# A change to a kernel

A Trainium2 kernel in raw Bass. Each change is traced through the code before it is run; then its result is given, and at the end why.

## The inputs

From the reference program:

~~~python
kernel_name = 'mk_cond_resid_d4_seqx_r8_f3dd64'
~~~

The reference program's inputs, by name, type and shape:

~~~text
x: float32 [32, 32, 128]
condB_zX: float32 [32]
condB_zY: float32 [32]
condB_zR: float32 [32]
itok_B_0_7: int32 [32]
itok_B_0_2: int32 [32]
L1_cond_weight: float32 [8, 128, 128]
L1_cond_bias: float32 [8, 128]
L2_cond_wi: float32 [512, 128]
L2_cond_wo: float32 [128, 512]
L2_cond_common_wi_a: float32 [16, 128]
L2_cond_common_wi_b: float32 [512, 16]
L2_cond_common_wo_a: float32 [16, 512]
L2_cond_common_wo_b: float32 [128, 16]
L2_cond_experts_wi_a: float32 [8, 16, 128]
L2_cond_experts_wi_b: float32 [8, 512, 16]
L2_cond_experts_wo_a: float32 [8, 16, 512]
L2_cond_experts_wo_b: float32 [8, 128, 16]
L3_cond_W1: float32 [128, 32]
L3_cond_b1: float32 [32]
L3_cond_v: float32 [32]
~~~

## The kernel

This version passes the check below.

~~~python
import concourse.bass as bass
from concourse import mybir
from contextlib import ExitStack
F32 = mybir.dt.float32
F32R = mybir.dt.float32r
I32 = mybir.dt.int32
ALU = mybir.AluOpType
ACT = mybir.ActivationFunctionType
AX = mybir.AxisListType
B, S, D = 32, 32, 128
E, R, F, A = 8, 16, 512, 32
P = 128
Q = P // S
G = B // Q
NC = 2
GC = G // NC
T = GC * P
NU = 4
GU = G // NU
BU = B // NU
TU = T * NC // NU
K = F // P
ROWS = 32
HELP = 3
WORD = 8
ALPHA = 2.0
NEG = -1e30
def columns(**widths):
    at, out = 0, {}
    for name, n in widths.items():
        out[name] = slice(at, at + n)
        at += n
    return out, at
PARTS = [(0, BU), (BU, BU), (2 * BU, 2 * BU)]
WARM = 7
IDS, N_IDS = columns(subject=B, mask=G, power=B)
FIRST, N_FIRST = columns(zX=B, zY=B, zR=B, row=1, expert=1, second=D)
SUBJECT, N_SUBJECT = columns(w=E * D, ident=P)
COMMON, N_COMMON = columns(wi_a=D, wi_b=F, wo_a=F, wo_b=D, bias=D)
W_IN, N_IN = columns(a=E * R, base=F)
W_OUT, N_OUT = columns(base=K * D, a=K * E * R, b=D)
POOL, N_POOL = columns(w1=A, v=P, b1=1, penalty=3 * S, count=3)
SEMAPHORES = [
    "d_x0", "d_ids", "d_common", "d_x1", "d_wout", "d_pool", "res_ready", "d_out", "grow_ready", "rest_ready",
    "x1_ready", "x1b_ready", "et_zeroed", "d_first", "centre_ready", "d_win", "a1h_ready", "a1l_ready",
    "bias_ready", "d_bin", "b1h_ready", "b1l_ready", "a2h_ready", "a2l_ready", "type_ready", "pen_part_ready",
    "pen_sum_ready", "pen_ready", "wb_ready", "y_done", "y_ready", "x2_ready", "x2h_ready", "low_ready",
    "lowh_ready", "hid_done", "hh_ready", "attn_done", "attn_ready", "x3n_done", "x3n_ready", "sd_ready",
    "e_ready", "d_wsub", "warm_ready", "words_ready", "wi_ready", "wih_ready", "wo_ready", "woh_ready",
    "near_ready", "along_ready", "second_done", "across_ready", "react_ready", "sums_ready", "yt_done",
    "x2l_ready", "low_done", "lowl_ready", "hl_ready", "mid_done", "mid_ready", "out_done", "x3_ready",
    "score_done", "smax_ready", "et_ready", "esum_ready", "den_ready", "rden_ready", "pooled_done",
    "zeros_ready", "centre_t_ready", "prod_ready", "hot_ready", "wi_done", "bias_done", "expert_ready", "wb_helped",
    "wil_ready", "wo_done", "wol_ready", "cnt_part_ready", "cnt_sum_ready", "cnt_ready",
]
def program(nc, ids, first, x_t, w_subject, common, w_in, b_in, w_out, pool_in, out):
    with ExitStack() as ctx:
        def sb(name, shape, dt=F32):
            return ctx.enter_context(nc.sbuf_tensor(name, shape, dt))
        def sem(name):
            return ctx.enter_context(nc.semaphore(name))
        ids_sb = sb("ids_sb", [P, N_IDS], I32)
        first_sb = sb("first_sb", [P, N_FIRST])
        x = sb("x", [P, B, S])
        wsub = sb("wsub", [P, N_SUBJECT])
        com = sb("com", [ROWS, N_COMMON])
        win = sb("win", [P, N_IN])
        bin_ = sb("bin_", [P, F])
        wout = sb("wout", [P, N_OUT])
        pin = sb("pin", [P, N_POOL])
        ident = wsub[:, SUBJECT["ident"]]
        zX, zY, zR = (first_sb[:, FIRST[n]] for n in ("zX", "zY", "zR"))
        warm = sb("warm", [P, 1])
        warmed = sb("warmed", [P, 1])
        zeros = sb("zeros", [P, T])
        centre_t = sb("centre_t", [P, B])
        centre = sb("centre", [P, B])
        near = sb("near", [P, B, S])
        along = sb("along", [P, B, S])
        grow = sb("grow", [P, B, S])
        rest = sb("rest", [P, B, S])
        react = sb("react", [P, B, S])
        across = sb("across", [P, B, S])
        sums = sb("sums", [P, B, S])
        x1 = sb("x1", [P, B, S])
        prod = sb("prod", [1, B])
        words = sb("words", [1, B // WORD], I32)
        hot = sb("hot", [ROWS, B])
        expert = sb("expert", [P, B])
        bias = sb("bias", [P, B])
        wb = sb("wb", [P, B, D])
        x1b = sb("x1b", [P, B, S])
        y = sb("y", [P, G, D])
        x2 = sb("x2", [P, NC * T])
        x2h = sb("x2h", [P, NC * T], F32R)
        x2l = sb("x2l", [P, NC * T], F32R)
        a1h, a1l = sb("a1h", [P, E * R], F32R), sb("a1l", [P, E * R], F32R)
        b1h, b1l = sb("b1h", [P, F], F32R), sb("b1l", [P, F], F32R)
        wi, wih, wil = sb("wi", [P, F]), sb("wih", [P, F], F32R), sb("wil", [P, F], F32R)
        wo, woh, wol = sb("wo", [P, K * D]), sb("woh", [P, K * D], F32R), sb("wol", [P, K * D], F32R)
        a2h, a2l = sb("a2h", [P, K * E * R], F32R), sb("a2l", [P, K * E * R], F32R)
        low, lowh, lowl = sb("low", [P, NC * T]), sb("lowh", [P, NC * T], F32R), sb("lowl", [P, NC * T], F32R)
        hh, hl = sb("hh", [P, NC, K, T], F32R), sb("hl", [P, NC, K, T], F32R)
        mid = sb("mid", [P, NC * T])
        x3 = sb("x3", [P, NC * T])
        is_type = sb("is_type", [P, 2, G])
        pen_part = sb("pen_part", [P, 2, G, S])
        pen_sum = sb("pen_sum", [P, G, S])
        pen = sb("pen", [P, G, S])
        cnt_part = sb("cnt_part", [P, 2, G])
        cnt_sum = sb("cnt_sum", [P, G])
        cnt = sb("cnt", [P, G])
        attn = sb("attn", [P, G, S])
        smax = sb("smax", [P, G])
        sd = sb("sd", [P, G, S])
        e = sb("e", [P, G, S])
        esum = sb("esum", [P, G])
        den = sb("den", [P, G])
        rden = sb("rden", [P, G])
        et = sb("et", [P, G, Q, S])
        x3n = sb("x3n", [P, G, D])
        res = sb("res", [P, G, D])
        bank = [ctx.enter_context(nc.psum_tensor(f"bank{i}", [P, T], F32)) for i in range(8)]
        PS_DIFF = [bank[0], bank[1], bank[5]]
        PS_YT = [bank[0], bank[1], bank[0], bank[1]]
        PS_Y = [bank[2], bank[3], bank[3], bank[3]]
        PS_HID = [bank[i] for i in (4, 2, 5, 1, 4, 2, 5, 4)]
        PS_LOW = [bank[6], bank[3]]
        PS_WARM, PS_WI, PS_WO, PS_BIAS = bank[5], bank[4], bank[7], bank[6]
        STEPS = [dict(g0=0, n=GC, out=bank[7], mid=bank[6], attn=bank[0], turn=bank[1], score=bank[3], pool=bank[2]),
                 dict(g0=GC, n=GC // 2, out=bank[7], mid=bank[6], attn=bank[0], turn=bank[1], score=bank[5],
                      pool=bank[0]),
                 dict(g0=GC + GC // 2, n=GC // 2, out=bank[4], mid=bank[2], attn=bank[3], turn=bank[6], score=bank[7],
                      pool=bank[3])]
        s = {n: sem(n) for n in SEMAPHORES}
        block = ctx.enter_context(nc.Block())
        def bcast(ap, axis, shape):
            return ap.unsqueeze(axis).to_broadcast(shape)
        def over_batch(ap):
            return bcast(ap, 2, [P, ap.shape[1], S])
        def by_batch(ap):
            return ap.rearrange("p (b s) -> p b s", s=S)
        def f32(ap):
            return ap.bitcast(F32)
        def batches(u):
            return slice(BU * u, BU * (u + 1))
        def part(i):
            return slice(PARTS[i][0], PARTS[i][0] + PARTS[i][1])
        def tokens(u):
            return slice(TU * u, TU * (u + 1))
        def tiles(step):
            return slice(step["g0"], step["g0"] + step["n"])
        def step_tokens(step):
            return slice(P * step["g0"], P * (step["g0"] + step["n"]))
        def load_words(engine, w0, w1):
            engine.wait_ge(s["words_ready"], 1)
            return nc.values_load_multi_w_load_instructions(
                words[0:1, w0:w1], engines=(engine.engine,), min_val=0, max_val=(E ** WORD - 1) * D)[1]
        def place(engine, word, b):
            return engine.snap((word >> (3 * (b % WORD))) & ((E - 1) * D))
        @block.sync
        def _(sp):
            sp.dma_start(ids_sb[:], ids).then_inc(s["d_ids"], 16)
            sp.dma_start(x[:, 0:B // 2], by_batch(x_t[:, 0:T])).then_inc(s["d_x0"], 16)
            sp.dma_start(com[:], common).then_inc(s["d_common"], 16)
            sp.dma_start(win[:], w_in).then_inc(s["d_win"], 16)
            sp.dma_start(bin_[:], b_in).then_inc(s["d_bin"], 16)
            sp.dma_start(x[:, B // 2:B], by_batch(x_t[:, T:2 * T])).then_inc(s["d_x1"], 16)
            sp.dma_start(wout[:], w_out).then_inc(s["d_wout"], 16)
            sp.dma_start(pin[:], pool_in).then_inc(s["d_pool"], 16)
            for n, step in enumerate(STEPS):
                sp.wait_ge(s["res_ready"], step["g0"] + step["n"])
                sp.dma_start(out[:, tiles(step)], res[:, tiles(step)]).then_inc(s["d_out"], 16)
            sp.wait_ge(s["d_out"], 16 * len(STEPS))
        @block.gpsimd
        def _(pool):
            def rate(i):
                bs = part(i)
                pool.tensor_tensor(grow[:, bs], x[:, bs], over_batch(zR[:, bs]), ALU.mult).then_inc(s["grow_ready"], 1)
                pool.wait_ge(s["grow_ready"], i + 1)
                pool.tensor_tensor(rest[:, bs], over_batch(centre[:, bs]), grow[:, bs], ALU.subtract)\
                    .then_inc(s["rest_ready"], 1)
            def add_bias(i):
                bs = part(i)
                pool.wait_ge(s["x1_ready"], i + 1)
                pool.tensor_tensor(x1b[:, bs], x1[:, bs], over_batch(bias[:, bs]), ALU.add).then_inc(s["x1b_ready"], 1)
            pool.memset(et[:], 0.0).then_inc(s["et_zeroed"], 1)
            (word,) = load_words(pool, 1, 2)
            helped = [(b, place(pool, word, b)) for b in range(2 * BU - HELP, 2 * BU)]
            pool.wait_ge(s["d_first"], 16)
            pool.wait_ge(s["centre_ready"], 1)
            pool.wait_ge(s["d_x0"], 16)
            rate(0)
            rate(1)
            pool.wait_ge(s["d_wsub"], 16)
            for b, at in helped:
                last = pool.tensor_copy(wb[:, b], wsub[:, bass.ds(at, D)])
            last.then_inc(s["wb_helped"], 1)
            pool.wait_ge(s["bias_ready"], 1)
            add_bias(0)
            add_bias(1)
            pool.wait_ge(s["d_win"], 16)
            pool.wait_ge(s["a1h_ready"], 1)
            pool.tensor_tensor(a1l[:], win[:, W_IN["a"]], f32(a1h[:]), ALU.subtract).then_inc(s["a1l_ready"], 1)
            pool.wait_ge(s["wih_ready"], 1)
            pool.tensor_tensor(wil[:], wi[:], f32(wih[:]), ALU.subtract).then_inc(s["wil_ready"], 1)
            pool.wait_ge(s["d_x1"], 16)
            rate(2)
            pool.wait_ge(s["d_bin"], 16)
            pool.wait_ge(s["b1h_ready"], 1)
            pool.tensor_tensor(b1l[:], bin_[:], f32(b1h[:]), ALU.subtract).then_inc(s["b1l_ready"], 1)
            pool.wait_ge(s["d_wout"], 16)
            pool.wait_ge(s["a2h_ready"], 1)
            pool.tensor_tensor(a2l[:], wout[:, W_OUT["a"]], f32(a2h[:]), ALU.subtract).then_inc(s["a2l_ready"], 1)
            pool.wait_ge(s["woh_ready"], 1)
            pool.tensor_tensor(wol[:], wo[:], f32(woh[:]), ALU.subtract).then_inc(s["wol_ready"], 1)
            add_bias(2)
            pool.wait_ge(s["type_ready"], 2)
            pool.wait_ge(s["d_pool"], 16)
            penalty = pin[:, POOL["penalty"]].rearrange("p (k l) -> p k l", k=3)
            for k in range(2):
                pool.tensor_tensor(pen_part[:, k], bcast(penalty[:, k + 1], 1, [P, G, S]),
                                   bcast(is_type[:, k], 2, [P, G, S]), ALU.mult).then_inc(s["pen_part_ready"], 1)
            pool.wait_ge(s["pen_part_ready"], 2)
            pool.tensor_tensor(pen_sum[:], pen_part[:, 0], pen_part[:, 1], ALU.add).then_inc(s["pen_sum_ready"], 1)
            pool.wait_ge(s["pen_sum_ready"], 1)
            pool.tensor_tensor(pen[:], pen_sum[:], bcast(penalty[:, 0], 1, [P, G, S]), ALU.add)\
                .then_inc(s["pen_ready"], 1)
        @block.scalar
        def _(act):
            def gather(b0, b1):
                for b in range(b0, b1):
                    at = place(act, loaded[b // WORD], b)
                    act.copy(wb[:, b], wsub[:, bass.ds(at, D)]).then_inc(s["wb_ready"], 1)
            def copy_y(u):
                act.wait_ge(s["y_done"], u + 1)
                act.copy(y[:, GU * u:GU * (u + 1)], PS_Y[u][:, 0:TU].rearrange("p (g d) -> p g d", g=GU))\
                    .then_inc(s["y_ready"], 1)
            def split_x2(u):
                act.wait_ge(s["x2_ready"], u + 1)
                act.copy(x2h[:, tokens(u)], x2[:, tokens(u)]).then_inc(s["x2h_ready"], 1)
            def split_low(c):
                act.wait_ge(s["low_ready"], c + 1)
                act.copy(lowh[:, T * c:T * (c + 1)], low[:, T * c:T * (c + 1)]).then_inc(s["lowh_ready"], 1)
            def relu(c, k):
                act.wait_ge(s["hid_done"], K * c + k + 1)
                act.activation(hh[:, c, k], PS_HID[K * c + k][:], ACT.Relu).then_inc(s["hh_ready"], 1)
            def tanh(n):
                step = STEPS[n]
                act.wait_ge(s["attn_done"], n + 1)
                act.activation(attn[:, tiles(step)].rearrange("p g l -> p (g l)"), step["attn"][:, 0:S * step["n"]],
                               ACT.Tanh, bias=pin[:, POOL["b1"]]).then_inc(s["attn_ready"], 1)
            def copy_x3n(n):
                step = STEPS[n]
                act.wait_ge(s["x3n_done"], n + 1)
                act.copy(x3n[:, tiles(step)], step["turn"][:, 0:P * step["n"]].rearrange("p (g d) -> p g d", d=D))\
                    .then_inc(s["x3n_ready"], 1)
            def exp(n):
                act.wait_ge(s["sd_ready"], n + 1)
                act.activation(e[:, tiles(STEPS[n])], sd[:, tiles(STEPS[n])], ACT.Exp).then_inc(s["e_ready"], 1)
            act.dma_start(first_sb[:], first).then_inc(s["d_first"], 16)
            act.dma_start(wsub[:], w_subject).then_inc(s["d_wsub"], 16)
            act.wait_ge(s["warm_ready"], 1)
            act.activation(warmed[:], warm[:], ACT.Tanh)
            loaded = load_words(act, 0, NU)
            act.wait_ge(s["d_wsub"], 16)
            gather(0, 2 * BU - HELP)
            copy_y(0)
            act.wait_ge(s["d_win"], 16)
            act.copy(a1h[:], win[:, W_IN["a"]]).then_inc(s["a1h_ready"], 1)
            act.wait_ge(s["wi_ready"], 1)
            act.copy(wih[:], wi[:]).then_inc(s["wih_ready"], 1)
            copy_y(1)
            split_x2(0)
            act.wait_ge(s["d_bin"], 16)
            act.copy(b1h[:], bin_[:]).then_inc(s["b1h_ready"], 1)
            split_x2(1)
            gather(2 * BU, 2 * BU + 3)
            act.wait_ge(s["d_wout"], 16)
            act.copy(a2h[:], wout[:, W_OUT["a"]]).then_inc(s["a2h_ready"], 1)
            act.wait_ge(s["wo_ready"], 1)
            act.copy(woh[:], wo[:]).then_inc(s["woh_ready"], 1)
            split_low(0)
            gather(2 * BU + 3, 3 * BU)
            relu(0, 0)
            relu(0, 1)
            gather(3 * BU, 3 * BU + 4)
            relu(0, 2)
            copy_y(2)
            relu(0, 3)
            gather(3 * BU + 4, 4 * BU)
            split_x2(2)
            copy_y(3)
            split_x2(3)
            split_low(1)
            relu(1, 0)
            relu(1, 1)
            act.wait_ge(s["d_pool"], 16)
            tanh(0)
            relu(1, 2)
            copy_x3n(0)
            relu(1, 3)
            exp(0)
            tanh(1)
            copy_x3n(1)
            exp(1)
            tanh(2)
            copy_x3n(2)
            exp(2)
        @block.vector
        def _(dve):
            def along_sequence(i):
                neighbours(i)
                scale_neighbours(i)
            def neighbours(i):
                bs = part(i)
                dve.tensor_tensor(near[:, bs, 1:S - 1], x[:, bs, 0:S - 2], x[:, bs, 2:S], ALU.add)\
                    .then_inc(s["near_ready"], 1)
                dve.tensor_scalar(near[:, bs, 0:S:S - 1], x[:, bs, 1:S - 1:S - 3], 2.0, None, ALU.mult)\
                    .then_inc(s["near_ready"], 1)
            def scale_neighbours(i):
                bs = part(i)
                dve.wait_ge(s["near_ready"], 2 * (i + 1))
                dve.tensor_tensor(along[:, bs], near[:, bs], over_batch(zY[:, bs]), ALU.mult)\
                    .then_inc(s["along_ready"], 1)
            def scale_second(i):
                bs = part(i)
                dve.wait_ge(s["second_done"], i + 1)
                dve.tensor_tensor(across[:, bs], by_batch(PS_DIFF[i][:, 0:S * PARTS[i][1]]), over_batch(zX[:, bs]),
                                  ALU.mult).then_inc(s["across_ready"], 1)
            def diffuse(i):
                bs = part(i)
                dve.wait_ge(s["rest_ready"], i + 1)
                dve.tensor_tensor(react[:, bs], rest[:, bs], x[:, bs], ALU.mult).then_inc(s["react_ready"], 1)
                dve.wait_ge(s["along_ready"], i + 1)
                dve.wait_ge(s["across_ready"], i + 1)
                dve.tensor_tensor(sums[:, bs], along[:, bs], across[:, bs], ALU.add).then_inc(s["sums_ready"], 1)
                dve.wait_ge(s["sums_ready"], i + 1)
                dve.wait_ge(s["react_ready"], i + 1)
                dve.tensor_tensor(x1[:, bs], sums[:, bs], react[:, bs], ALU.add).then_inc(s["x1_ready"], 1)
            def add_x2(u):
                dve.wait_ge(s["yt_done"], u + 1)
                dve.wait_ge(s["x1b_ready"], min(u, 2) + 1)
                dve.tensor_tensor(by_batch(x2[:, tokens(u)]), by_batch(PS_YT[u][:, 0:TU]), x1b[:, batches(u)], ALU.add)\
                    .then_inc(s["x2_ready"], 1)
            def split_x2(u):
                ts = tokens(u)
                dve.wait_ge(s["x2h_ready"], u + 1)
                dve.tensor_tensor(x2l[:, ts], x2[:, ts], f32(x2h[:, ts]), ALU.subtract).then_inc(s["x2l_ready"], 1)
            def pick_low(c):
                bs = slice(B // NC * c, B // NC * (c + 1))
                dve.wait_ge(s["low_done"], c + 1)
                dve.tensor_tensor(by_batch(low[:, T * c:T * (c + 1)]), by_batch(PS_LOW[c][:]), over_batch(expert[:, bs]),
                                  ALU.mult).then_inc(s["low_ready"], 1)
            def split_low(c):
                ts = slice(T * c, T * (c + 1))
                dve.wait_ge(s["lowh_ready"], c + 1)
                dve.tensor_tensor(lowl[:, ts], low[:, ts], f32(lowh[:, ts]), ALU.subtract).then_inc(s["lowl_ready"], 1)
            def relu_rest(c, k):
                dve.wait_ge(s["hh_ready"], K * c + k + 1)
                dve.scalar_tensor_tensor(out=hl[:, c, k], in0=PS_HID[K * c + k][:], scalar=0.0,
                                         in1=f32(hh[:, c, k]), op0=ALU.max, op1=ALU.subtract).then_inc(s["hl_ready"], 1)
            def pick_mid(n):
                step = STEPS[n]
                bs = slice(Q * step["g0"], Q * (step["g0"] + step["n"]))
                dve.wait_ge(s["mid_done"], n + 1)
                dve.tensor_tensor(by_batch(mid[:, step_tokens(step)]), by_batch(step["mid"][:, 0:P * step["n"]]),
                                  over_batch(expert[:, bs]), ALU.mult).then_inc(s["mid_ready"], 1)
            def add_x3(n):
                step = STEPS[n]
                ts = step_tokens(step)
                dve.wait_ge(s["out_done"], n + 1)
                dve.tensor_tensor(x3[:, ts], step["out"][:, 0:P * step["n"]], x2[:, ts], ALU.add)\
                    .then_inc(s["x3_ready"], 1)
            def softmax(n):
                step = STEPS[n]
                gs, w = tiles(step), step["n"]
                masked = step["score"][:, 0:S * w].rearrange("p (g l) -> p g l", g=w)
                dve.wait_ge(s["score_done"], n + 1)
                dve.tensor_reduce(smax[:, gs], masked, AX.X, ALU.max).then_inc(s["smax_ready"], 1)
                dve.wait_ge(s["smax_ready"], n + 1)
                dve.tensor_tensor(sd[:, gs], masked, bcast(smax[:, gs], 2, [P, w, S]), ALU.subtract)\
                    .then_inc(s["sd_ready"], 1)
            def turn(n):
                gs = tiles(STEPS[n])
                dve.wait_ge(s["e_ready"], n + 1)
                for q in range(Q):
                    qs = slice(S * q, S * (q + 1))
                    last = dve.transpose(et[qs, gs, q, :], e[qs, gs])
                last.then_inc(s["et_ready"], 1)
                dve.tensor_reduce(esum[:, gs], e[:, gs], AX.X, ALU.add).then_inc(s["esum_ready"], 1)
                dve.wait_ge(s["esum_ready"], n + 1)
                dve.tensor_tensor(den[:, gs], esum[:, gs], cnt[:, gs], ALU.mult).then_inc(s["den_ready"], 1)
                dve.wait_ge(s["den_ready"], n + 1)
                dve.reciprocal(rden[:, gs], den[:, gs]).then_inc(s["rden_ready"], 1)
            def finish(n):
                step = STEPS[n]
                dve.wait_ge(s["rden_ready"], n + 1)
                dve.wait_ge(s["pooled_done"], step["g0"] + step["n"])
                dve.wait_ge(s["x3n_ready"], n + 1)
                for i in range(step["n"]):
                    g = step["g0"] + i
                    dve.scalar_tensor_tensor(out=res[:, g], in0=step["pool"][:, P * i:P * (i + 1)],
                                             scalar=rden[:, g:g + 1], in1=x3n[:, g], op0=ALU.mult,
                                             op1=ALU.add).then_inc(s["res_ready"], 1)
            dve.memset(zeros[:], 0.0).then_inc(s["zeros_ready"], 1)
            dve.memset(warm[:], 0.0).then_inc(s["warm_ready"], 1)
            dve.wait_ge(s["d_ids"], 16)
            dve.tensor_tensor(prod[:], ids_sb[0:1, IDS["subject"]], ids_sb[0:1, IDS["power"]], ALU.mult)\
                .then_inc(s["prod_ready"], 1)
            dve.wait_ge(s["prod_ready"], 1)
            with nc.allow_low_precision(reason="multiples of D below 2 ** 24 of it are exact in float32"):
                dve.tensor_reduce(words[:], prod[:].rearrange("p (w k) -> p w k", k=WORD), AX.X, ALU.add)\
                    .then_inc(s["words_ready"], 1)
            dve.wait_ge(s["d_first"], 16)
            dve.tensor_scalar(hot[:], ids_sb[0:ROWS, IDS["subject"]], first_sb[0:ROWS, FIRST["row"]], None, ALU.is_equal)\
                .then_inc(s["hot_ready"], 1)
            dve.scalar_tensor_tensor(out=centre_t[:], in0=zY, scalar=-2.0, in1=zR, op0=ALU.mult, op1=ALU.add)\
                .then_inc(s["centre_t_ready"], 1)
            dve.wait_ge(s["centre_t_ready"], 1)
            dve.tensor_scalar(centre[:], centre_t[:], 1.0, None, ALU.add).then_inc(s["centre_ready"], 1)
            dve.wait_ge(s["d_x0"], 16)
            along_sequence(0)
            neighbours(1)
            scale_second(0)
            diffuse(0)
            dve.wait_ge(s["bias_done"], 1)
            dve.tensor_copy(bias[:], PS_BIAS[:, 0:B]).then_inc(s["bias_ready"], 1)
            scale_neighbours(1)
            scale_second(1)
            diffuse(1)
            dve.wait_ge(s["wi_done"], 1)
            dve.wait_ge(s["d_win"], 16)
            dve.scalar_tensor_tensor(out=wi[:], in0=PS_WI[:], scalar=ALPHA, in1=win[:, W_IN["base"]],
                                     op0=ALU.mult, op1=ALU.add).then_inc(s["wi_ready"], 1)
            dve.wait_ge(s["d_x1"], 16)
            neighbours(2)
            dve.tensor_scalar(expert[:], ids_sb[:, IDS["subject"]], first_sb[:, FIRST["expert"]], ALPHA, ALU.is_equal,
                              ALU.mult).then_inc(s["expert_ready"], 1)
            add_x2(0)
            add_x2(1)
            split_x2(0)
            split_x2(1)
            dve.wait_ge(s["wo_done"], 1)
            dve.wait_ge(s["d_wout"], 16)
            dve.scalar_tensor_tensor(out=wo[:], in0=PS_WO[:], scalar=ALPHA, in1=wout[:, W_OUT["base"]],
                                     op0=ALU.mult, op1=ALU.add).then_inc(s["wo_ready"], 1)
            scale_second(2)
            dve.wait_ge(s["expert_ready"], 1)
            pick_low(0)
            scale_neighbours(2)
            split_low(0)
            diffuse(2)
            relu_rest(0, 0)
            for k in range(2):
                dve.tensor_scalar(is_type[:, k], ids_sb[:, IDS["mask"]], float(k), None, ALU.is_equal)\
                    .then_inc(s["type_ready"], 1)
            relu_rest(0, 1)
            relu_rest(0, 2)
            add_x2(2)
            relu_rest(0, 3)
            split_x2(2)
            add_x2(3)
            split_x2(3)
            count = pin[:, POOL["count"]]
            dve.wait_ge(s["d_pool"], 16)
            dve.wait_ge(s["type_ready"], 2)
            for k in range(2):
                dve.tensor_scalar(cnt_part[:, k], is_type[:, k], count[:, k + 1:k + 2], None, ALU.mult)\
                    .then_inc(s["cnt_part_ready"], 1)
            dve.wait_ge(s["cnt_part_ready"], 2)
            dve.tensor_tensor(cnt_sum[:], cnt_part[:, 0], cnt_part[:, 1], ALU.add).then_inc(s["cnt_sum_ready"], 1)
            dve.wait_ge(s["cnt_sum_ready"], 1)
            dve.tensor_scalar(cnt[:], cnt_sum[:], count[:, 0:1], None, ALU.add).then_inc(s["cnt_ready"], 1)
            pick_mid(0)
            pick_low(1)
            split_low(1)
            add_x3(0)
            relu_rest(1, 0)
            relu_rest(1, 1)
            relu_rest(1, 2)
            softmax(0)
            relu_rest(1, 3)
            dve.wait_ge(s["et_zeroed"], 1)
            dve.wait_ge(s["cnt_ready"], 1)
            turn(0)
            pick_mid(1)
            add_x3(1)
            pick_mid(2)
            softmax(1)
            add_x3(2)
            turn(1)
            finish(0)
            softmax(2)
            finish(1)
            turn(2)
            finish(2)
        @block.tensor
        def _(pe):
            def product(o, wh, wl, vh, vl, start, stop, vl_ready):
                pe.matmul(o, wh, vh, start=start, stop=False)
                pe.matmul(o, wl, vh, start=False, stop=False)
                pe.wait_ge(*vl_ready)
                return pe.matmul(o, wh, vl, start=False, stop=stop)
            def keep_warm(n):
                for _ in range(n):
                    pe.matmul(PS_WARM[:, 0:P], zeros[:, 0:P], zeros[:, 0:P], start=True, stop=True)
            def second_difference(i, h):
                b0 = PARTS[i][0] + BU * h
                return pe.matmul(PS_DIFF[i][:, TU * h:TU * (h + 1)], first_sb[:, FIRST["second"]], x[:, b0:b0 + BU],
                                 start=True, stop=True)
            def common_out(k):
                wo_a = com[:, COMMON["wo_a"]]
                return pe.matmul(PS_WO[:, D * k:D * (k + 1)], wo_a[:, P * k:P * (k + 1)], com[:, COMMON["wo_b"]],
                                 start=True, stop=True)
            def subject(u):
                pe.wait_ge(s["wb_ready"], BU * (u + 1) - (HELP if u else 0))
                pe.wait_ge(s["x1_ready"], min(u, 2) + 1)
                if u >= 2:
                    pe.wait_ge(s["y_ready"], u)
                for g in range(GU):
                    for q in range(Q):
                        b = BU * u + Q * g + q
                        last = pe.matmul(PS_Y[u][S * q:S * (q + 1), D * g:D * (g + 1)], x1[:, b], wb[:, b],
                                         start=True, stop=True)
                last.then_inc(s["y_done"], 1)
            def turn_y(u):
                pe.wait_ge(s["y_ready"], u + 1)
                if PS_YT[u] is PS_HID[K - 1] and u >= 2:
                    pe.wait_ge(s["hl_ready"], K)
                for g in range(GU):
                    last = pe.transpose(PS_YT[u][:, P * g:P * (g + 1)], y[:, GU * u + g], ident)
                last.then_inc(s["yt_done"], 1)
            def chunk(c):
                return slice(T * c, T * (c + 1))
            def of_tokens(u0, u1):
                t0 = T * (TU * u0 // T)
                return slice(TU * u0 - t0, TU * u1 - t0), slice(TU * u0, TU * u1), (s["x2l_ready"], u1)
            def down(u0, u1):
                cols, ts, x2l_ready = of_tokens(u0, u1)
                pe.wait_ge(s["x2h_ready"], u1)
                if u0 >= NU // NC:
                    pe.wait_ge(s["y_ready"], NU)
                return product(PS_LOW[TU * u0 // T][:, cols], a1h[:], a1l[:], x2h[:, ts], x2l[:, ts], True, True,
                               x2l_ready)
            def base(u0, u1, k):
                n = K * (TU * u0 // T) + k
                cols, ts, x2l_ready = of_tokens(u0, u1)
                if n >= K:
                    pe.wait_ge(s["hl_ready"], 1 + max(m for m in range(n) if PS_HID[m] is PS_HID[n]))
                ks = slice(P * k, P * (k + 1))
                product(PS_HID[n][:, cols], wih[:, ks], wil[:, ks], x2h[:, ts], x2l[:, ts], cols.start == 0, False,
                        x2l_ready)
            def lora(c, k):
                pe.wait_ge(s["lowh_ready"], c + 1)
                ks = slice(P * k, P * (k + 1))
                product(PS_HID[K * c + k][:], b1h[:, ks], b1l[:, ks], lowh[:, chunk(c)], lowl[:, chunk(c)],
                        False, True, (s["lowl_ready"], c + 1)).then_inc(s["hid_done"], 1)
            def hidden_columns(n):
                step = STEPS[n]
                c = step["g0"] // GC
                return c, slice(P * (step["g0"] - GC * c), P * (step["g0"] - GC * c + step["n"])), P * step["n"]
            def to_mid(n, k):
                c, cols, w = hidden_columns(n)
                pe.wait_ge(s["hh_ready"], K * c + k + 1)
                ks = slice(P * k, P * (k + 1))
                m = product(STEPS[n]["mid"][:, 0:w], a2h[:, ks], a2l[:, ks], hh[:, c, k, cols], hl[:, c, k, cols],
                            k == 0, k == K - 1, (s["hl_ready"], K * c + k + 1))
                if k == K - 1:
                    m.then_inc(s["mid_done"], 1)
            def to_out(n, k):
                c, cols, w = hidden_columns(n)
                pe.wait_ge(s["hh_ready"], K * c + k + 1)
                ks = slice(P * k, P * (k + 1))
                product(STEPS[n]["out"][:, 0:w], woh[:, ks], wol[:, ks], hh[:, c, k, cols], hl[:, c, k, cols],
                        k == 0, False, (s["hl_ready"], K * c + k + 1))
            def up(n):
                pe.wait_ge(s["mid_ready"], n + 1)
                pe.matmul(STEPS[n]["out"][:, 0:P * STEPS[n]["n"]], wout[:, W_OUT["b"]], mid[:, step_tokens(STEPS[n])],
                          start=False, stop=True).then_inc(s["out_done"], 1)
            def mask(n):
                pe.matmul(STEPS[n]["score"][:, 0:S * STEPS[n]["n"]], ident,
                          pen[:, tiles(STEPS[n])].rearrange("p g l -> p (g l)"), start=True, stop=False)
            def attend(n):
                step = STEPS[n]
                w = S * step["n"]
                pe.wait_ge(s["x3_ready"], n + 1)
                x3v = x3[:, step_tokens(step)].rearrange("p (g q l) -> p q g l", q=Q, l=S)
                for q in range(Q):
                    last = pe.matmul(step["attn"][S * q:S * (q + 1), 0:w], pin[:, POOL["w1"]], x3v[:, q],
                                     start=True, stop=True)
                last.then_inc(s["attn_done"], 1)
                if n:
                    pe.wait_ge(s["x3n_ready"], n)
                for i in range(step["n"]):
                    g = step["g0"] + i
                    last = pe.transpose(step["turn"][:, P * i:P * (i + 1)], x3[:, P * g:P * (g + 1)], ident)
                last.then_inc(s["x3n_done"], 1)
            def score(n):
                step = STEPS[n]
                pe.wait_ge(s["attn_ready"], n + 1)
                pe.matmul(step["score"][:, 0:S * step["n"]], pin[:, POOL["v"]],
                          attn[:, tiles(step)].rearrange("p g l -> p (g l)"), start=False, stop=True)\
                    .then_inc(s["score_done"], 1)
            def pooled(n, i0, i1):
                step = STEPS[n]
                pe.wait_ge(s["et_ready"], n + 1)
                pe.wait_ge(s["x3n_ready"], n + 1)
                for i in range(i0, i1):
                    g = step["g0"] + i
                    pe.matmul(step["pool"][:, P * i:P * (i + 1)], et[:, g].rearrange("p q l -> p (q l)"), x3n[:, g],
                              start=True, stop=True).then_inc(s["pooled_done"], 1)
            pe.wait_ge(s["zeros_ready"], 1)
            keep_warm(WARM)
            pe.wait_ge(s["d_first"], 16)
            pe.wait_ge(s["d_x0"], 16)
            second_difference(0, 0).then_inc(s["second_done"], 1)
            second_difference(1, 0).then_inc(s["second_done"], 1)
            pe.wait_ge(s["d_common"], 16)
            pe.wait_ge(s["hot_ready"], 1)
            pe.matmul(PS_BIAS[:, 0:B], com[:, COMMON["bias"]], hot[:], start=True, stop=True)\
                .then_inc(s["bias_done"], 1)
            pe.matmul(PS_WI[:], com[:, COMMON["wi_a"]], com[:, COMMON["wi_b"]], start=True, stop=True)\
                .then_inc(s["wi_done"], 1)
            common_out(0)
            common_out(1)
            subject(0)
            common_out(2)
            common_out(3).then_inc(s["wo_done"], 1)
            keep_warm(1)
            pe.wait_ge(s["wb_helped"], 1)
            subject(1)
            turn_y(0)
            pe.wait_ge(s["d_x1"], 16)
            second_difference(2, 0)
            turn_y(1)
            second_difference(2, 1).then_inc(s["second_done"], 1)
            pe.wait_ge(s["a1h_ready"], 1)
            pe.wait_ge(s["a1l_ready"], 1)
            pe.wait_ge(s["bias_ready"], 1)
            down(0, 1)
            pe.wait_ge(s["wih_ready"], 1)
            pe.wait_ge(s["wil_ready"], 1)
            base(0, 1, 0)
            base(0, 1, 1)
            down(1, 2).then_inc(s["low_done"], 1)
            base(1, 2, 0)
            base(1, 2, 1)
            pe.wait_ge(s["across_ready"], len(PARTS))
            base(0, 2, 2)
            base(0, 2, 3)
            pe.wait_ge(s["b1h_ready"], 1)
            pe.wait_ge(s["b1l_ready"], 1)
            lora(0, 0)
            lora(0, 1)
            lora(0, 2)
            lora(0, 3)
            subject(2)
            pe.wait_ge(s["a2h_ready"], 1)
            pe.wait_ge(s["a2l_ready"], 1)
            to_mid(0, 0)
            to_mid(0, 1)
            turn_y(2)
            subject(3)
            pe.wait_ge(s["woh_ready"], 1)
            pe.wait_ge(s["wol_ready"], 1)
            to_out(0, 0)
            turn_y(3)
            to_out(0, 1)
            to_mid(0, 2)
            to_out(0, 2)
            to_mid(0, 3)
            down(2, 4).then_inc(s["low_done"], 1)
            to_out(0, 3)
            base(2, 4, 0)
            up(0)
            base(2, 4, 1)
            base(2, 4, 2)
            lora(1, 0)
            lora(1, 1)
            pe.wait_ge(s["d_pool"], 16)
            pe.wait_ge(s["pen_ready"], 1)
            pe.wait_ge(s["low_ready"], NC)
            mask(0)
            attend(0)
            lora(1, 2)
            score(0)
            base(2, 4, 3)
            lora(1, 3)
            for k in range(K - 1):
                to_mid(1, k)
            for k in range(K - 1):
                to_out(1, k)
            to_mid(1, K - 1)
            to_out(1, K - 1)
            for k in range(K):
                to_mid(2, k)
            up(1)
            mask(1)
            for k in range(2):
                to_out(2, k)
            attend(1)
            for k in range(2, K):
                to_out(2, k)
            score(1)
            up(2)
            pe.wait_ge(s["x3_ready"], 2)
            mask(2)
            pooled(0, 0, 2)
            attend(2)
            pooled(0, 2, 4)
            score(2)
            pooled(1, 0, 2)
            pooled(2, 0, 2)
def score_weights(v):
    import numpy as np
    w = np.zeros((P, P), v.dtype)
    for q in range(Q):
        w[A * q:A * (q + 1), S * q:S * (q + 1)] = v[:, None]
    return w
def kernel(x, condB_zX, condB_zY, condB_zR, itok_B_0_7, itok_B_0_2, L1_cond_weight, L1_cond_bias, L2_cond_wi,
           L2_cond_wo, L2_cond_common_wi_a, L2_cond_common_wi_b, L2_cond_common_wo_a, L2_cond_common_wo_b,
           L2_cond_experts_wi_a, L2_cond_experts_wi_b, L2_cond_experts_wo_a, L2_cond_experts_wo_b, L3_cond_W1,
           L3_cond_b1, L3_cond_v):
    import numpy as np
    import concourse.bacc as bacc
    from concourse.bass_utils import run_bass_kernel_spmd
    f32 = np.float32
    def side(*parts):
        return np.concatenate([np.asarray(p) for p in parts], axis=1)
    def everywhere(row):
        return np.tile(np.asarray(row), (P, 1))
    def per_row(a):
        return np.repeat(np.asarray(a).reshape(G, Q).T, S, axis=0)
    row = np.arange(P)
    second = np.zeros((D, D), f32)
    for d in range(D):
        second[d, d] = -2.0
        second[d - 1 if d else d + 1, d] += 1.0
        second[d + 1 if d < D - 1 else d - 1, d] += 1.0
    j, l = np.meshgrid(row % S, np.arange(S), indexing="ij")
    masks = [l != j, l <= j, l >= j]
    penalty = [np.where(m, 0.0, NEG).astype(f32) for m in masks]
    count = [m.sum(1, keepdims=True).astype(f32) for m in masks]
    against = lambda a: [a[0], a[1] - a[0], a[2] - a[0]]
    power = everywhere(D * E ** (np.arange(B) % WORD)).astype(np.int32)
    arrays = {
        "ids": side(everywhere(itok_B_0_7), per_row(itok_B_0_2), power),
        "first": side(everywhere(condB_zX), everywhere(condB_zY), everywhere(condB_zR), row[:, None].astype(f32),
                      (row // R)[:, None].astype(f32), second),
        "x_t": np.asarray(x).transpose(2, 0, 1).reshape(D, B * S),
        "w_subject": side(np.asarray(L1_cond_weight).transpose(2, 0, 1).reshape(D, E * D), np.eye(P, dtype=f32)),
        "common": side(*(np.pad(np.asarray(a), ((0, ROWS - a.shape[0]), (0, 0)))
                         for a in (L2_cond_common_wi_a, np.asarray(L2_cond_common_wi_b).T, L2_cond_common_wo_a,
                                   np.asarray(L2_cond_common_wo_b).T, L1_cond_bias))),
        "w_in": side(np.asarray(L2_cond_experts_wi_a).reshape(E * R, D).T, np.asarray(L2_cond_wi).T),
        "b_in": np.asarray(L2_cond_experts_wi_b).transpose(0, 2, 1).reshape(E * R, F),
        "w_out": side(np.asarray(L2_cond_wo).T.reshape(K, P, D).transpose(1, 0, 2).reshape(P, K * D),
                      np.asarray(L2_cond_experts_wo_a).transpose(2, 0, 1).reshape(K, P, E * R)
                      .transpose(1, 0, 2).reshape(P, K * E * R),
                      np.asarray(L2_cond_experts_wo_b).transpose(0, 2, 1).reshape(E * R, D)),
        "pool_in": side(L3_cond_W1, score_weights(np.asarray(L3_cond_v)), np.tile(np.asarray(L3_cond_b1), Q)[:, None],
                        *against(penalty), *against(count)),
    }
    nc = bacc.Bacc("TRN2", target_bir_lowering=False, num_devices=1)
    args = []
    for name, a in arrays.items():
        a = arrays[name] = np.ascontiguousarray(a)
        args.append(nc.dram_tensor(name, a.shape, mybir.dt.from_np(a.dtype), kind="ExternalInput").ap())
    out = nc.dram_tensor("out", (P, G, D), F32, kind="ExternalOutput").ap()
    program(nc, *args, out)
    got = run_bass_kernel_spmd(nc, [arrays], core_ids=[0]).results[0]["out"]
    return got.reshape(Q, S, G, D).transpose(2, 0, 1, 3).reshape(B, S, D)
~~~

## The check

Each version is built for the chip and then run in the instruction-level simulator with its race detector on. The run must end, and the outputs must be finite and agree with the reference within bounds. A version can fail by a data race, a semaphore race, a deadlock, NaN or inf, wrong values, a read of memory that it has not written, or a refusal by the build. The simulator fills memory that was never written with NaN and refuses most reads of bytes that still belong to an earlier tile.

## Change 1, to the kernel above

~~~diff
--- before.py
+++ after.py
@@ -50,7 +50,7 @@
     "near_ready", "along_ready", "second_done", "across_ready", "react_ready", "sums_ready", "yt_done",
     "x2l_ready", "low_done", "lowl_ready", "hl_ready", "mid_done", "mid_ready", "out_done", "x3_ready",
     "score_done", "smax_ready", "et_ready", "esum_ready", "den_ready", "rden_ready", "pooled_done",
-    "zeros_ready", "centre_t_ready", "prod_ready", "hot_ready", "wi_done", "bias_done", "expert_ready", "wb_helped",
+    "zeros_ready", "centre_t_ready", "prod_ready", "hot_ready", "wi_done", "bias_done", "expert_ready", "scaled_ready", "res_last", "wb_helped",
     "wil_ready", "wo_done", "wol_ready", "cnt_part_ready", "cnt_sum_ready", "cnt_ready",
 ]
 def program(nc, ids, first, x_t, w_subject, common, w_in, b_in, w_out, pool_in, out):
@@ -119,6 +119,7 @@
         rden = sb("rden", [P, G])
         et = sb("et", [P, G, Q, S])
         x3n = sb("x3n", [P, G, D])
+        scaled = sb("scaled", [P, G, D])
         res = sb("res", [P, G, D])
         bank = [ctx.enter_context(nc.psum_tensor(f"bank{i}", [P, T], F32)) for i in range(8)]
         PS_DIFF = [bank[0], bank[1], bank[5]]
@@ -169,7 +170,10 @@
             sp.dma_start(wout[:], w_out).then_inc(s["d_wout"], 16)
             sp.dma_start(pin[:], pool_in).then_inc(s["d_pool"], 16)
             for n, step in enumerate(STEPS):
-                sp.wait_ge(s["res_ready"], step["g0"] + step["n"])
+                if n < len(STEPS) - 1:
+                    sp.wait_ge(s["res_ready"], n + 1)
+                else:
+                    sp.wait_ge(s["res_last"], step["n"])
                 sp.dma_start(out[:, tiles(step)], res[:, tiles(step)]).then_inc(s["d_out"], 16)
             sp.wait_ge(s["d_out"], 16 * len(STEPS))
         @block.gpsimd
@@ -226,6 +230,11 @@
             pool.wait_ge(s["pen_sum_ready"], 1)
             pool.tensor_tensor(pen[:], pen_sum[:], bcast(penalty[:, 0], 1, [P, G, S]), ALU.add)\
                 .then_inc(s["pen_ready"], 1)
+            for n in range(len(STEPS) - 1):
+                gs = tiles(STEPS[n])
+                pool.wait_ge(s["x3n_ready"], n + 1)
+                pool.wait_ge(s["scaled_ready"], gs.stop)
+                pool.tensor_tensor(res[:, gs], scaled[:, gs], x3n[:, gs], ALU.add).then_inc(s["res_ready"], 1)
         @block.scalar
         def _(act):
             def gather(b0, b1):
@@ -258,6 +267,14 @@
             def exp(n):
                 act.wait_ge(s["sd_ready"], n + 1)
                 act.activation(e[:, tiles(STEPS[n])], sd[:, tiles(STEPS[n])], ACT.Exp).then_inc(s["e_ready"], 1)
+            def scale_pooled(n, i0, i1):
+                step = STEPS[n]
+                act.wait_ge(s["rden_ready"], n + 1)
+                act.wait_ge(s["pooled_done"], step["g0"] + step["n"])
+                for i in range(i0, i1):
+                    g = step["g0"] + i
+                    act.activation(scaled[:, g], step["pool"][:, P * i:P * (i + 1)], ACT.Copy, scale=rden[:, g:g + 1])\
+                        .then_inc(s["scaled_ready"], 1)
             act.dma_start(first_sb[:], first).then_inc(s["d_first"], 16)
             act.dma_start(wsub[:], w_subject).then_inc(s["d_wsub"], 16)
             act.wait_ge(s["warm_ready"], 1)
@@ -306,7 +323,10 @@
             exp(1)
             tanh(2)
             copy_x3n(2)
+            scale_pooled(0, 0, 3)
             exp(2)
+            scale_pooled(0, 3, 4)
+            scale_pooled(1, 0, 2)
         @block.vector
         def _(dve):
             def along_sequence(i):
@@ -402,7 +422,7 @@
                     g = step["g0"] + i
                     dve.scalar_tensor_tensor(out=res[:, g], in0=step["pool"][:, P * i:P * (i + 1)],
                                              scalar=rden[:, g:g + 1], in1=x3n[:, g], op0=ALU.mult,
-                                             op1=ALU.add).then_inc(s["res_ready"], 1)
+                                             op1=ALU.add).then_inc(s["res_last"], 1)
             dve.memset(zeros[:], 0.0).then_inc(s["zeros_ready"], 1)
             dve.memset(warm[:], 0.0).then_inc(s["warm_ready"], 1)
             dve.wait_ge(s["d_ids"], 16)
@@ -490,9 +510,7 @@
             softmax(1)
             add_x3(2)
             turn(1)
-            finish(0)
             softmax(2)
-            finish(1)
             turn(2)
             finish(2)
         @block.tensor
~~~

### Trace

1. Hunks in order.
- `SEMAPHORES` gains `scaled_ready` and `res_last`.
- A new SBUF buffer `scaled` of shape [P, G, D] appears.
- Sync waits `res_ready` at n + 1 for steps 0 and 1, and `res_last` at `step["n"]` for step 2.
- GpSimd gets a two-trip loop adding `scaled` and `x3n` into `res`.
- Scalar gets `scale_pooled`, called as (0,0,3) before `exp(2)`, then as (0,3,4) and (1,0,2) after it.
- Vector's `finish` now increments `res_last`.
- Vector loses the calls `finish(0)` and `finish(1)`.

2. Sizes. G = 8, GC = 4, D = 128. STEPS cover tiles 0:4, 4:6 and 6:8. `scaled` takes 8·128·4 = 4096 bytes per partition. Does it fit? The large terms are:
- hh and hl, 32768 together
- eight [P,B,S] buffers from near to x1, 32768
- wb, 16384
- the x2 trio and the low trio, 12288 each
- the wi trio and the wo trio, 6144 each
- mid and x3, 8192
- x, x1b, y, et, x3n and res, 24576
- b1h/b1l and a2h/a2l, 8192
- the DMA-loaded arrays other than x, 21688
- zeros, 2048

With the small buffers the old total is about 192.8 thousand bytes, and the new one about 196.9 thousand. The Trainium skill's SBUF page gives roughly 208 KiB usable, 212992 bytes. The margin is near 16 KB, so space holds. The semaphore list is below the 256 on the core, of which some are reserved, with two more names.

3. Scalar's new instruction: `act.activation(scaled[:, g], step["pool"][:, P * i:P * (i + 1)], ACT.Copy, scale=rden[:, g:g + 1])`. The output is [128,128] fp32 in SBUF, and the input is [128,128] fp32 in PSUM. The scale is a [128,1] SBUF operand. Is a per-partition scale legal? The Trainium skill's ScalarE page describes scale and bias as immediates or per-partition pointers, and lists copy among the functions present in every table set. The bias is left at its default of none added, so the result is pooled · rden, the first half of the old `scalar_tensor_tensor`.

4. Who writes `rden` before it is read? `turn(n)` ends in `dve.reciprocal(rden[:, gs], den[:, gs]).then_inc(s["rden_ready"], 1)`. Scalar waits for `rden_ready` at 1 for tiles 0:4 and at 2 for tiles 4:6. Increments come one per `turn`, in Vector's order, so each value names its slice.

5. PSUM for step 0, `pool=bank[2]`. `pooled(0,0,2)` and `pooled(0,2,4)` give `pooled_done` 2 and then 4. `scale_pooled(0,...)` waits for 0 + 4 = 4, even for i = 0, so all four matmuls into bank 2 have completed. Does PE write bank 2 later? The remaining writes are `score(2)` into bank 7, `pooled(1)` into bank 0 and `pooled(2)` into bank 3. None touches bank 2. Does Vector read bank 2 at that time? Its last use there is `pick_mid(2)`, and `up(2)` waits `mid_ready` 3 before `pooled(0,0,2)`. No collision is left in bank 2.

6. PSUM for step 1, `pool=bank[0]`. Scalar waits for 4 + 2 = 6, the count after `pooled(1,0,2)`. PE's next matmuls use bank 3. The earlier reader of bank 0 was `tanh(1)`, on Scalar's own queue before `copy_x3n(1)`; `pooled(1)` waits `x3n_ready` 2. Order stands on both sides.

7. Step 2, bank 3. Vector's `finish(2)` waits `rden_ready` 3, `pooled_done` 8 and `x3n_ready` 3, and issues two instructions, each incrementing `res_last`. Scalar reads only banks 2 and 0 at the end, so Scalar and Vector do not meet in bank 3.

8. Does moving `scale_pooled(0,0,3)` ahead of `exp(2)` make a cycle? It needs `pooled_done` 4. PE order is `pooled(0,0,2)`, `attend(2)`, `pooled(0,2,4)`, `score(2)`. `pooled(0)` needs `et_ready` 1 and `x3n_ready` 1, both from work already issued. `attend(2)` needs `x3_ready` 3, from `add_x3(2)`, which Vector issues before `turn(1)`, and `x3n_ready` 2, from `copy_x3n(1)`, earlier on Scalar. `pooled(0,2,4)` therefore never waits for `exp(2)`. `score(2)` needs `attn_ready` 3 from `tanh(2)`, also earlier on Scalar.

9. Vector's tail is now `turn(1)`, `softmax(2)`, `turn(2)`, `finish(2)`. `softmax(2)` waits `score_done` 3, free of the new Scalar work. `turn(2)` waits `e_ready` 3, from `exp(2)`, which follows only `scale_pooled(0,0,3)`. `pooled(2)` needs `et_ready` 3 and follows `pooled(1)`, which needs `et_ready` 2 from `turn(1)`. `scale_pooled(1)` needs `pooled_done` 6, before PE stalls for `et_ready` 3. Every wait has a supplier ahead of it; no cycle.

10. Removed waits. `finish(0)` and `finish(1)` carried Vector waits on `rden_ready`, `pooled_done` and `x3n_ready` at steps 0 and 1. Did a later Vector write lean on them? `softmax(2)` reads bank 7 and writes smax and sd 6:8. Bank 7's old reader, `add_x3(1)`, is Vector's own, and `mask(2)` sits after `pe.wait_ge(s["x3_ready"], 2)`. `turn(2)` writes et, esum, den and rden at 6:8, while PE reads et 0:6 and Scalar reads rden 0:6. The slices are disjoint.

11. GpSimd's loop. Trip 0 has gs = 0:4, waiting `x3n_ready` 1 and `scaled_ready` 4. Scalar's increments are 3 + 1 = 4, then 2 more. Trip 1 has gs = 4:6, waiting `x3n_ready` 2 and `scaled_ready` 6. `gs.stop` is 4 and 6, so the counts agree. `scaled_ready` is raised only by Scalar, whose queue the skill calls strict FIFO, so 4 cannot be met without tile 3. All operands are [128, n, 128] fp32 in SBUF, so GpSimd's lack of PSUM access does not matter. Partitions match one to one, and nothing on GpSimd comes after to be starved.

12. Sync. Step 0 waits `res_ready` 1 and sends 0:4. Step 1 waits 2 and sends 4:6. Step 2 waits `res_last` 2 and sends 6:8. Splitting the names keeps GpSimd and Vector from raising one semaphore. With a single shared name, the wait at 2 could have been met by the wrong engine; here each name has one raiser. `d_out` still reaches 48.

13. Values: res = pooled · rden + x3n, in fp32 with one rounding moved, well inside any bound.

14. Weighing: the riskiest new access is Scalar's read of bank 2 ahead of `exp(2)`, closed by `act.wait_ge(s["pooled_done"], step["g0"] + step["n"])`, with the PE order keeping it live. A small doubt remains about how the builder takes Copy with a pointer scale. The forecast is that the version passes.

Verdict before the run: it passes the check (chance of passing: 94 in 100).

### Result

The version passed the check.

## Why change 1 passed

A near version failed with a data race:

~~~text
PsumBankConflict: PSUM bank conflict (core 0): Activation READ(bank2) and the earlier PE WRITE(bank2) both use PSUM bank 2, partitions 0-31, and nothing orders them: the earlier instruction is PE instruction #225 and engine Activation is only synchronized with PE instructions through #223.
Prior Instruction I-1078 :  PE Matmult out=[dt.float32@bank2_set+384:[[512, 128], [1, 128]]] in=[dt.float32@x3n_set+384:[[1024, 128], [1, 128]], dt.float32@et_set+384:[[1024, 128], [1, 128]]] start_tensor_calc=True stop_tensor_calc=True tile_size=(128, 128) tile_position=(0, 0)  update:S[pooled_done]++1
[cut]
~~~

From that version to this one:

~~~diff
--- before.py
+++ after.py
@@ -268,10 +268,10 @@
                 act.wait_ge(s["sd_ready"], n + 1)
                 act.activation(e[:, tiles(STEPS[n])], sd[:, tiles(STEPS[n])], ACT.Exp).then_inc(s["e_ready"], 1)
-            def scale_pooled(n):
+            def scale_pooled(n, i0, i1):
                 step = STEPS[n]
                 act.wait_ge(s["rden_ready"], n + 1)
-                for i in range(step["n"]):
+                act.wait_ge(s["pooled_done"], step["g0"] + step["n"])
+                for i in range(i0, i1):
                     g = step["g0"] + i
-                    act.wait_ge(s["pooled_done"], g + 1)
                     act.activation(scaled[:, g], step["pool"][:, P * i:P * (i + 1)], ACT.Copy, scale=rden[:, g:g + 1])\
                         .then_inc(s["scaled_ready"], 1)
@@ -324,7 +324,8 @@
             tanh(2)
             copy_x3n(2)
-            scale_pooled(0)
+            scale_pooled(0, 0, 3)
             exp(2)
-            scale_pooled(1)
+            scale_pooled(0, 3, 4)
+            scale_pooled(1, 0, 2)
         @block.vector
         def _(dve):
~~~

The likeliest place to break was Scalar's new read of a pooled bank. `scale_pooled` reads `step["pool"]`, which is `bank[2]` for step 0, and PE fills that bank with four matmuls, one 128-column slice each.

The passing version puts `act.wait_ge(s["pooled_done"], step["g0"] + step["n"])` before the loop. Step 0 therefore waits for 4 and step 1 for 6, so every matmul into the bank has completed before the first slice is read.

The near version waited inside the loop with `act.wait_ge(s["pooled_done"], g + 1)`. That covers only the slice about to be read. Its message names an Activation read of bank2 against PE instruction #225, whose output starts at `bank2_set+384`, the slice of i = 3. Activation was synchronized only through #223. The message does not print which slice Activation was reading; likely it was an earlier one.

The rule is in both sources. The message calls it a conflict on PSUM bank 2, partitions 0-31. The Trainium skill's PSUM page says two engines on one bank and quadrant collide even at disjoint columns, so guarding by slice is not enough. On the chip this could raise `PSUM_COLLISION` where the two accesses overlap in time (not run).

The removed `finish(0)` and `finish(1)` had the same whole-step wait on Vector, and `finish(2)` keeps it.

The trace in hindsight. The forecast was right. Step 5 decided it: it noted that Scalar waits for 0 + 4 = 4 "even for i = 0, so all four matmuls into bank 2 have completed", which is the difference the near version's message exposes. Step 6 repeats it for bank 0 at 6.

The space total recounts to 192784 bytes before and 196880 after, and the semaphore counts 4, 6, 1, 2 and 48 agree with the code.

Step 3 rested partly on a guess, that the default bias adds nothing. The pass settles for build and simulator that Copy with a pointer scale is accepted and gives right values; it says nothing about the chip.

To carry over. When a PSUM evacuation moves to another engine, check that its wait covers every matmul into that bank and quadrant that does not itself wait for the evacuation, not only the slice being read.
